# A change to a kernel

A Trainium2 kernel in raw Bass. Each change is traced through the code before it is run; then its result is given, and at the end why.

## The inputs

From the reference program:

~~~python
kernel_name = 'mk_vit_tower_cls_d2_tok_img1024_r4_02f7ba'
~~~

The reference program's inputs, by name, type and shape:

~~~text
x: float32 [64, 64, 64, 3]
cls_tok: float32 [1, 1, 256]
L0_tok_W: float32 [768, 256]
L0_attn_W_qkv: float32 [768, 256]
L0_attn_b_qkv: float32 [768]
L0_attn_W_out: float32 [256, 256]
L0_attn_b_out: float32 [256]
L0_ffn_in_proj_w: float32 [768, 256]
L0_ffn_in_proj_b: float32 [768]
L0_ffn_out_proj_w: float32 [256, 256]
L0_ffn_out_proj_b: float32 [256]
L0_ffn_gate_w: float32 [8, 256]
L0_ffn_gate_b: float32 [8]
L0_ffn_expert_w: float32 [8, 256, 256]
L0_ffn_expert_b: float32 [8, 256]
L0_ffn_ln1_w: float32 [256]
L0_ffn_ln1_b: float32 [256]
L0_ffn_ln2_w: float32 [256]
L0_ffn_ln2_b: float32 [256]
L1_attn_w_gate: float32 [256, 4]
L1_attn_w_q: float32 [256, 128]
L1_attn_w_k: float32 [4, 256, 128]
L1_attn_w_v: float32 [4, 256, 256]
L1_attn_w_gk1: float32 [4, 256, 16]
L1_attn_w_gk2: float32 [4, 16, 128]
L1_attn_b_gk: float32 [4, 128]
L1_attn_w_ks: float32 [256, 128]
L1_attn_w_vs: float32 [256, 256]
L1_attn_w_gk1s: float32 [256, 16]
L1_attn_w_gk2s: float32 [16, 128]
L1_attn_b_gks: float32 [128]
L1_attn_w_g: float32 [256, 256]
L1_attn_w_o: float32 [256, 256]
L1_attn_norm_w: float32 [64]
L1_ffn_Wr: float32 [256, 8]
L1_ffn_Wg: float32 [8, 256, 512]
L1_ffn_Wu: float32 [8, 256, 512]
L1_ffn_Wd: float32 [8, 512, 256]
L1_ffn_Sg: float32 [256, 512]
L1_ffn_Su: float32 [256, 512]
L1_ffn_Sd: float32 [512, 256]
~~~

## The kernel

This version passes the check below. Parts that the changes do not touch are left out, as marked.

~~~python
from contextlib import ExitStack
import concourse.bass as bass
from concourse import mybir
F32 = mybir.dt.float32
BF16 = mybir.dt.bfloat16
U32 = mybir.dt.uint32
ALU = mybir.AluOpType
ACT = mybir.ActivationFunctionType
AX = mybir.AxisListType
B, PATCHES, S = 64, 16, 17
E = 256
KC = E // 128
FEAT = 768
FC = FEAT // 128
# ... lines 15 to 19 left out
H0, D0 = 16, 16
NE0 = 8
H1, DK, DV = 4, 32, 64
MEM, CAP, LOW = 4, 9, 16
# ... lines 24 to 29 left out
QSCALE1 = float(DK) ** -0.5
SLOTS_USED = CAP * SEQS
DECAYS = (PAIRM + 1) * 128
GATES = MEM + 1
# ... lines 34 to 60 left out
PACKS = {
    "tok": [("w_tok", FC * E), ("cls_rows", E)],
    "l0": [("wqk0", KC * 2 * E), ("wv0", KC * E), ("wo0", KC * E), ("bqk0", 4), ("bv0", E), ("bo0", E),
           ("headmask", 2), ("ones_by_half", 64),
           ("wqk1", KC * 2 * E), ("wv1", KC * E), ("wo1", KC * E), ("bqk1", 4), ("bv1", E), ("bo1", E),
           ("rope_cos", E), ("rope_sin", 128)],
    "l0f": [("w_gate0", KC * NE0), ("b_gate0", NE0), ("w_exp0", KC * NE0 * E), ("b_exp0", E),
            ("ln1_w", E), ("ln1_b", E), ("ln2_w", E), ("ln2_b", E)],
    "l1": [("w_gg", KC * (E + MEM)), ("wq", KC * 128), ("wks", KC * 128), ("wvs", KC * E),
           ("wk", KC * MEM * 128), ("wv", KC * MEM * E), ("bgk", DECAYS), ("upto", TOK), ("same", TOK), ("seq9", 1),
           ("iota64", SLOT), ("window_m", MCOLS), ("window_s", DALL - DM), ("hsel", H1),
           ("bmask9", 3 * SEQS), ("bmask17", SEQS), ("w_o", KC * E), ("w_r", KC * NE1), ("norm_w", E)],
}
PACKS["route"] = [("turner", 128), ("tri", TOK), ("ones", 128), ("row_marks", 3 * MARKS), ("eight", NE1), ("step_e", NE1),
# ... lines 75 to 80 stand in the diff
EARLY = sum(w for k, w in ARENA.items() if k != "l1") // EW
FREED = 2
TAIL_TILES = 4
AHEAD = 4
WIDE = FF // 128 * TOK
def view(ap, off, *dims):
    return bass.AP(ap.tensor, ap.offset + off, [list(ap.ap[0])] + [list(d) for d in dims])
PLACES = {
    "pe": {
        "begin_first": (165.5, 414, 568.8, 641, 701.5),
        "front_first": (-440.7, -354.8, -310.1, -260.6, -258.5, -159, -132.9, -109, -77.5, -65.7, -61.1, -5, 20.8, 24.3, 51.7,
                        62.2, 117.2, 160.3, 204, 213.9, 231.6, 247.6, 270.2, 270.2, 309.9, 387.2),
        "back": (-258.9, -258.9, -258.9, -249.8, -233.7, -181.3, -128, -101.8, -30.8, -14.1, 15, 36, 36.6, 39, 41.4,
                 65, 108.8, 118.8, 124, 124, 142.4, 153.1, 196.7, 213.4, 239.1, 259.3),
        "begin": (339.6, 474.3, 523.5, 555.1, 747.1),
        "front": (-516.4, -308.9, -234.9, -226.4, -185, -159.9, -122.1, -20.5, 16.1, 27.5, 41.6, 79.5, 91.3, 161.1,
                  198.9, 220.4, 221.2, 234.4, 278.7, 279.9, 284.8, 311.2, 340.5, 375.7, 402.9, 440.3),
        "route": (298.7, 319.7, 392.8),
# ... lines 99 to 106 left out
        "shared": (-121.4, -121.4, -121.4, -54.4, -37.3, -8.1, 9.9, 43.2, 47.9, 54.9, 66.8, 166.7),
    },
    "act": {
# ... lines 110 to 112 left out
        "back": (-217.1, -210.2, -204.5, -166, -154.9, -154.9, -72.9, -1.5, 28.5, 29.4, 58.3, 58.3, 58.5, 60.5, 89.9,
                 89.9, 102.8, 120.9, 131.6),
        "begin": (224.3, 402.6),
        "front": (-494.3, -214.1, -195.6, -191.8, -175.1, -98.9, 37, 66, 92.8, 105, 105, 111, 115.9, 124.8, 130.9, 137,
                  160.3, 179.6),
        "route": (165.2, 171.6),
# ... lines 119 to 126 left out
        "shared": (-141.8, -72.2, -70.3, -20.1, 10.1, 16.7, 50.8, 73.5),
    },
    "pool": {
        "begin_first": (33.5,),
        "front_first": (-350.7, -256.4, -240.5, -22.7, 75.2, 390.9),
        "back": (-513, -470.7, -288.3, -264.1, -240.7, -228.2, -207.5, -180.9, -152.8, 29.1),
        "begin": (-92,),
        "front": (-423.4, -365.6, -217, -8.4, 83, 197),
        "route": (69.9,),
# ... lines 136 to 140 left out
        "shared": (),
    },
    "dve": {
# ... lines 144 to 146 left out
        "back": (-452.2, -363.3, -300.6, -297.6, -249.6, -204, -176.9, -104.7, -6.2, 44.6, 126.7, 158, 193.8, 231.5,
                 313.7, 324.2),
        "begin": (551.7, 592.3, 707.7, 782),
        "front": (-487.4, -423.5, -387, -300, -250.7, -232.3, -196.9, -144.5, -92.8, 26.4, 56.1, 91.4, 119.4, 128.5,
                  183.9, 226.6, 274.7, 305, 425.2, 427, 438.6, 541.3, 577.4, 637.7, 679.4, 799.5),
        "route": (504.6, 527.9, 619),
# ... lines 153 to 160 left out
        "shared": (-71.4, -58.6, -35, -20, 23, 25.8, 29.6, 87.4, 105.6, 131.5, 170.2, 357.2),
    },
}
class Steps:
    def __init__(self, eng, sem):
        self.eng, self.sem, self.n = eng, sem, 0
    def mark(self, ins):
        ins.then_inc(self.sem, 1)
        self.n += 1
    def wait(self):
        self.eng.wait_ge(self.sem, self.n)
    def end(self):
        self.wait()
        self.eng.sem_clear(self.sem)
# ... lines 175 to 187 left out
def placed(places, half):
    for n, _ in enumerate(half):
        yield places[n]
def all_groups(eng, name, begin, front, back, route, shared, once=lambda: None):
    at = PLACES[name]
    b = lambda u, i, key="begin": placed(at[key], begin(u, i))
    f = lambda u, i, key="front": placed(at[key], front(u, i))
    k = lambda u, i, key="back": placed(at[key], back(u, i))
    r = lambda u, i, key="route": placed(at[key], route(u, i))
    weave(b(0, 0, "begin_first"))
    once()
    weave(f(0, 0, "front_first"), b(1, 0, "begin_first"))
    for i in range(PAIRS - 1):
        weave(in_turn(k(0, i), b(0, i + 1)), f(1, i), r(0, i))
        weave(in_turn(k(1, i), b(1, i + 1)), f(0, i + 1), r(1, i))
    weave(k(0, PAIRS - 1, "back_mid"), f(1, PAIRS - 1, "front_last"), r(0, PAIRS - 1, "route_mid"))
    weave(in_turn(k(1, PAIRS - 1, "back_last"), r(1, PAIRS - 1, "route_last")), placed(at["shared"], shared()))
def tower_kernel(nc, xp_d, packs_d, masks_d, experts_d, xs_d, out_d):
    with ExitStack() as ctx, ExitStack() as phase1:
# ... lines 207 to 210 left out
        def sem(name):
            return ctx.enter_context(nc.semaphore(name))
        PS = [ctx.enter_context(nc.psum_tensor(f"ps{u}", [128, 4, 512], F32)) for u in (0, 1)]
        pack = {"route": keep("pack_route", [128, WIDTH["route"]])}
# ... lines 215 to 221 left out
        for k, w in ARENA.items():
            pack[k] = arena[:, used:used + w]
            used += w
        area = sb("area", [128, AREA])
        pack["gk"] = area[:, 0:WIDTH["gk"]]
        xp = [pack["patches"][:, u * FC * TOK:(u + 1) * FC * TOK] for u in (0, 1)]
        C = {}
        for k, parts in PACKS.items():
            at = 0
            for name, w in parts:
                C[name] = pack[k][:, at:at + w]
# ... lines 233 to 235 left out
        wgk = sb("gate_weights", [128, GATES * KC * 128])
# ... lines 237 to 264 left out
        nbq = [sb(f"minus_bq{k}", [128, KC]) for k in (0, 1)]
# ... lines 266 to 273 left out
        U = [pack["area0"], area]
# ... lines 275 to 292 left out
        x_landed = [sem(f"x_landed{u}") for u in (0, 1)]
        tok_used = [sem(f"tok_used{u}") for u in (0, 1)]
        landed = {k: sem(f"landed_{k}") for k in ("start", "small", "l0", "late")}
        out_stored = sem("out_stored")
        scattered = [sem(f"scattered{u}") for u in (0, 1)]
        xn_free = [sem(f"xn_free{u}") for u in (0, 1)]
        placed_rows = [sem(f"placed_rows{u}") for u in (0, 1)]
        chosen, counted_rows = sem("chosen"), sem("counted_rows")
        x_kept = [sem(f"x_kept{u}") for u in (0, 1)]
        own_r = sem("dve_route_step")
        cleared = sem("rows_cleared")
        (sh_gated, sh_upped, sh_logged, sh_low, sh_sig, sh_inner, sh_downed, sh_added, sh_act, sh_dve) = (sem(n) for n in (
            "sh_gated", "sh_upped", "sh_logged", "sh_low", "sh_sig", "sh_inner", "sh_downed", "sh_added", "sh_act", "sh_dve"))
        w_landed = sem("expert_weights_landed")
        pool_ready = sem("pool_ready")
        own_f = {e: sem(f"{e}_front_step") for e in ("dve", "act")}
        own_b = {e: sem(f"{e}_back_step") for e in ("dve", "act")}
        stats, rstd_ready, norm = (
            {"a": sem(f"{n}_begin"), "f": sem(f"{n}_front"), "b": sem(f"{n}_back")} for n in (
                "stats", "rstd_ready", "norm"))
        turned, turn_copied = ({"a": sem(f"{n}_begin"), "f": sem(f"{n}_front"), "b": sem(f"{n}_back")} for n in (
            "turned", "turn_copied"))
        projected, gate, logits, softmaxed = ({"f": sem(f"{n}_front"), "b": sem(f"{n}_back")} for n in (
            "projected", "gate", "logits", "softmaxed"))
        qkv, q_copied, k_split, v_copied = ([sem(f"{n}_{k}") for k in (0, 1)] for n in (
            "qkv", "q_copied", "k_split", "v_copied"))
        (scores, maxed, exped, p_turned, pt_act, pt_dve, rden, rden_copied, av, attended,
         res_ready, roped, experts, exp_read, c_ready, c_turned, c_copied, bias_ready) = (sem(n) for n in (
# ... lines 321 to 326 stand in the diff
         decays, exponents, sh_exponents, dexped_m, dexped, mem_prod, sh_pairs, a_prod, a_spread, om_prod, om_copied, o_prod, gated,
         rms_ms, rms_ready, gs_ready, gs_scaled, g_copied) = (sem(n) for n in (
            "sh_prod", "vs_prod", "sh_copied", "routed", "counted", "onehot", "weighted", "gathered",
            "xg_copied", "oh_turned", "oh_copied", "qm_prod", "qm_copied", "vm_prod",
            "z_prod", "z_ready", "lned", "sig_in", "sig_out", "decays", "exponents", "sh_exponents", "dexped_m", "dexped", "mem_prod", "sh_pairs",
            "a_prod", "a_spread", "om_prod", "om_copied", "o_prod", "gated", "rms_ms", "rms_ready", "gs_ready", "gs_scaled", "g_copied"))
        def tokens(u, i):
            return LAST_TOK if isinstance(i, int) and (u, i) == (0, 0) else TOK
        def slot(u, i):
            return (2 * i + u - 1) % GROUPS if isinstance(i, int) else 2 * i + u
        def nth(i, k, per_half, u):
            return i * (2 * per_half) + (u * per_half + k + 1)
        sh_e = [AbM[0][:, n * WIDE:(n + 1) * WIDE] for n in (0, 1)]
        sh_h = [vM[0][:, 0:WIDE], vS[0][:, 0:WIDE]]
        LNF, LNB, TF, TC, TB = 2, 2, 3, 3, 3
        ROOTS = 4
        UU = (0, 1)
        block_ctx = ExitStack()
        block = block_ctx.enter_context(nc.Block())
        @block.sync
# ... lines 347 to 357 stand in the diff
            sp.wait_ge(landed["late"], 32)
            for e in range(NE1):
                sp.dma_start(xs_d[e * REGION:(e + 1) * REGION, :].rearrange("(n p) e -> p n e", p=128),
                             view(blank[:], 0, [0, FULL], [1, E + MARKS])).then_inc(cleared, 16)
            sp.dma_start(xs_d[NE1 * REGION:, :], blank[:]).then_inc(cleared, 16)
            for i in range(PAIRS - 1):
                for u in UU:
                    sp.wait_ge(tok_used[u], i + 1)
                    sp.dma_start(xp[u], xp_d[2 * i + 2 + u]).then_inc(x_landed[u], 16)
                for u in UU:
                    sp.wait_ge(scattered[u], i * 32 + 32)
                    sp.sem_inc(xn_free[u], 1)
            sp.wait_ge(stats["a"], nth(PAIRS - 1, 0, 1, 1))
            load_expert = lambda e: sp.dma_start(arena[:, e * EW:(e + 1) * EW], experts_d[:, e * EW:(e + 1) * EW])
            load_expert(0).then_inc(w_landed, 16)
            sp.wait_ge(w_landed, 16)
            sp.wait_ge(norm["b"], nth(PAIRS - 1, 0, LNB, 1))
            for e in range(1, EARLY):
                load_expert(e).then_inc(w_landed, 16)
            sp.wait_ge(dexped_m, nth(PAIRS - 1, 1, PAIRM, 1))
            sp.wait_ge(dexped, nth(PAIRS - 1, 2, SB, 1))
# ... lines 379 to 381 left out
        def _(pe):
            mm, tp = nc.tensor.matmul, nc.tensor.transpose
            pe.wait_ge(landed["start"], 32)
# ... lines 385 to 390 left out
            def gate_product(u, tk, w, n, at=0):
                for c in range(KC):
                    last = mm(PS[u][:tk, 0, 0:FILL_G], xT[u][:, (at + c) * TOK:(at + c) * TOK + tk],
                              view(C[w], c * n, [1, FILL_G]), start=(c == 0), stop=(c == KC - 1))
                return last
            def rows_product(u, tk, bank, w, n, at=0):
                for c in range(KC):
                    last = mm(PS[u][:tk, bank, 0:n], xT[u][:, (at + c) * TOK:(at + c) * TOK + tk],
                              w[:, c * n:(c + 1) * n], start=(c == 0), stop=(c == KC - 1))
                return last
            def v_product(u, tk, k):
                rows_product(u, tk, 2, C[f"wv{k}"], E).then_inc(qkv[k], 1)
            def qk_products(u, tk, k):
                for j in (2, 3, 0, 1):
                    for c in range(KC):
                        w = C[f"wqk{k}"][:, c * 2 * E + j * 128:c * 2 * E + (j + 1) * 128]
                        last = mm(PS[u][:, j // 2, (j % 2) * TOK:(j % 2) * TOK + tk], w,
# ... lines 408 to 413 stand in the diff
                if u == 1:
                    pe.wait_ge(fuse_copied, 1)
                for c in range(FC):
# ... lines 417 to 422 stand in the diff
                yield
                pe.wait_ge(turn_copied["a"], nth(i, 0, 1, u))
                yield
                pe.wait_ge(landed["l0"], 16)
                pe.wait_ge(placed_rows[u], i + 1)
                qk_products(u, TOK, 0)
                yield
                v_product(u, TOK, 0)
            def front(u, i):
                tk = tokens(u, i)
# ... lines 433 to 438 stand in the diff
                        pe.wait_ge(roped, nth(i, 0, 1, u))
                        turn(u, tk, "f", chunks(rr[u], tk), bank=0)
                        yield
                        pe.wait_ge(turn_copied["f"], nth(i, 0, TC, u))
                        v_product(u, tk, 1)
                        yield
                        pe.wait_ge(turn_copied["f"], nth(i, 1, TC, u))
                        qk_products(u, tk, 1)
                    yield
                    pe.wait_ge(landed["small"], 32)
                    pe.wait_ge(q_copied[k], nth(i, 0, 1, u))
                    pe.wait_ge(k_split[k], nth(i, 0, 1, u))
                    for b in range(4):
                        if b == 2:
# ... lines 453 to 455 left out
                        mm(view(PS[u][:tk, b, :], 0, [TOK, 4], [1, tk]), masks[strip, 0:tk],
                           view(masks[strip], (1 + k) * TOK, [0, 4], [1, tk]), start=True, stop=False)
                    for c in range(KC):
                        for b in range(4):
                            strip = slice(32 * b, 32 * b + 32)
                            last = mm(view(PS[u][:tk, b, :], 2 * c * TOK, [TOK, 2], [1, tk]),
# ... lines 462 to 473 left out
                    for c in range(KC):
                        yield
                        pe.wait_ge((pt_act, pt_dve)[c], nth(i, k, 2, u))
                        for half in (0, 1):
                            for q in range(4):
                                hd = 8 * c + 2 * q + half
                                last = mm(PS[u][32 * q:32 * q + 32, 1, c * TOK:c * TOK + tk], C["ones_by_half"][:tk, half * 32:(half + 1) * 32],
# ... lines 481 to 483 left out
                        for half in (0, 1):
                            for q in range(4):
                                hd = 8 * c + 2 * q + half
                                last = mm(PS[u][32 * q:32 * q + 32, 0, c * TOK:c * TOK + tk], vS[u][:tk, hd * 32:(hd + 1) * 32],
# ... lines 488 to 496 left out
                pe.wait_ge(landed["late"], 32)
                pe.wait_ge(turn_copied["f"], nth(i, 2, TC, u))
                gate_product(u, tk, "w_gate0", NE0).then_inc(gate["f"], 1)
                for j in range(4):
# ... lines 501 to 503 left out
                    for c in range(KC):
                        last = mm(PS[u][:tk, 1 + j % 3, :], xT[u][:, c * TOK:c * TOK + tk],
# ... lines 506 to 508 left out
                    if j == 2:
# ... lines 510 to 514 left out
                        mm(PS[u][:tk, 0, 256:512], cT[u][:NE0, :tk], C["b_exp0"][:NE0, :], start=True, stop=True).then_inc(bias_ready, 1)
            def back(u, i):
# ... lines 517 to 521 left out
                pe.wait_ge(landed["late"], 32)
# ... lines 523 to 527 left out
                for n, w in enumerate(("wq", "wks")):
                    for c in range(KC):
                        last = mm(PS[u][:, 2, n * TOK:(n + 1) * TOK], C[w][:, c * 128:(c + 1) * 128], x1[c], start=(c == 0), stop=(c == KC - 1))
                last.then_inc(sh_prod, 1)
                yield
                for c in range(KC):
                    last = mm(PS[u][:TOK, 3, 0:E], x1[c], C["wvs"][:, c * E:(c + 1) * E], start=(c == 0), stop=(c == KC - 1))
# ... lines 535 to 537 left out
                mm(PS[u][:tk, 0, 8:8 + MEM], C["upto"][:tk, :tk], rt[u][:tk, :], start=True, stop=True)
                mm(PS[u][:tk, 0, 12:12 + MEM], C["same"][:tk, :tk], rt[u][:tk, :], start=True, stop=True).then_inc(counted, 1)
# ... lines 540 to 542 left out
                for c in range(KC):
                    last = mm(PS[u][:, 1, c * 256:(c + 1) * 256], xn[u][:tk, c * 128:(c + 1) * 128], OH[u][:tk, :], start=True, stop=True)
# ... lines 545 to 554 left out
                gates = lambda j, c: wgk[:, (j * KC + c) * 128:(j * KC + c + 1) * 128]
                for mp in range(PAIRM):
                    for c in range(KC):
                        for side in (0, 1):
                            m, p = 2 * mp + side, side * SLOT
                            mm(PS[u][p:p + SLOT, 3, mp * 128:(mp + 1) * 128], xg[u][:, c * 256 + m * SLOT:c * 256 + (m + 1) * SLOT],
                               gates(m, c), start=(c == 0), stop=(c == KC - 1), skip_group_check=True)
                for c in range(KC):
                    last = mm(PS[u][:, 3, PAIRM * 128:DECAYS], xTs[u][:, c * 128:(c + 1) * 128], gates(MEM, c), start=(c == 0), stop=(c == KC - 1))
                last.then_inc(z_prod, 1)
                yield
                for c in range(KC):
                    mm(PS[u][:, 1, 0:256], C["wq"][:, c * 128:(c + 1) * 128], xg[u][:, c * 256:(c + 1) * 256], start=(c == 0), stop=(c == KC - 1))
                for m in range(MEM):
                    for c in range(KC):
                        n = min(FILL_G, (MEM - m) * SLOT)
                        last = mm(PS[u][:, 1, 256 + m * SLOT:256 + m * SLOT + n], C["wk"][:, (c * MEM + m) * 128:(c * MEM + m + 1) * 128],
# ... lines 572 to 574 left out
                for m in range(MEM):
                    if m == 2:
                        yield
                    for c in range(KC):
                        p = (m % 2) * SLOT
                        last = mm(PS[u][p:p + SLOT, 2, (m // 2) * E:(m // 2 + 1) * E],
# ... lines 581 to 584 left out
                def mem_exponents(mp):
                    for side in (0, 1):
                        r = slice(side * SLOT, (side + 1) * SLOT)
                        last = mm(PS[u][:, side, 0:MCOLS], lgz[u][r, mp * 128:(mp + 1) * 128], C["window_m"][r, :], start=True, stop=True)
                    last.then_inc(exponents, 1)
                def sh_exponents_of(b, bank):
                    lo, hi = S_BANKS[b]
                    mm(PS[u][:, bank, 0:hi - lo], lgz[u][:TOK + 1, PAIRM * 128:DECAYS], C["window_s"][:TOK + 1, lo - DM:hi - DM],
# ... lines 593 to 608 left out
                for mp in range(PAIRM):
# ... lines 610 to 614 left out
                    for p, steps in enumerate(M_PARTS):
                        at, wide = M_AT[p]
                        for t in steps:
                            for side in (0, 1):
# ... lines 619 to 621 left out
                                last = mm(PS[u][side * SLOT:side * SLOT + wide, 3, col:col + n], U[u][:, e:e + wide],
                                          qMh[u][:, (m * CAP + t) * QH:(m * CAP + t) * QH + n], start=True, stop=True, skip_group_check=True)
                last.then_inc(a_prod, 1)
                for p, steps in enumerate(S_PARTS):
# ... lines 626 to 630 left out
                    for t in steps:
                        n = QH
                        last = mm(PS[u][:wide, 0, t * QH:t * QH + n], U[u][:, at + (t - steps[0]) * wide:at + (t - steps[0] + 1) * wide],
# ... lines 634 to 638 left out
                for mp in range(PAIRM):
                    for hd in range(H1):
                        n = min(FILL_G, E - hd * DV)
                        last = mm(PS[u][:, 1, mp * E + hd * DV:mp * E + hd * DV + n], AbM[u][:, (mp * H1 + hd) * 128:(mp * H1 + hd + 1) * 128],
# ... lines 643 to 648 left out
                for mp in range(PAIRM):
                    mm(PS[u][:tk, 2, 0:E], ohT[u][:, mp * TOK:mp * TOK + tk], oM[u][:, mp * E:(mp + 1) * E],
                       start=(mp == 0), stop=False, skip_group_check=True)
                for hd in range(H1):
                    last = mm(PS[u][:tk, 2, hd * DV:(hd + 1) * DV], AbS[u][:TOK, hd * TOK:hd * TOK + tk],
# ... lines 654 to 661 left out
            def route(u, i):
# ... lines 663 to 671 left out
                mm(PS[u][:tk, 0, 16:16 + NE1], C["tri"][:tk, :tk], both[u][:tk, :], start=True, stop=True)
                mm(PS[u][:, 0, 24:24 + NE1], C["ones"][:tk, :], both[u][:tk, :], start=True, stop=True).then_inc(counted_rows, 1)
            def shared():
                w_up = lambda p, c, f: arena[:, (p * KC + c) * FF + f * 128:(p * KC + c) * FF + (f + 1) * 128]
                def gated(n):
# ... lines 677 to 682 left out
                    for f in range(FF // 128):
                        for c in range(KC):
                            last = mm(PS[0][:, 3 * (n % 2), f * TOK:(f + 1) * TOK], w_up(0, c, f),
                                      xT_all[:, (c * GROUPS + n) * TOK:(c * GROUPS + n + 1) * TOK], start=(c == 0), stop=(c == KC - 1))
                    last.then_inc(sh_gated, 1)
                def upped(n):
                    if n >= 1:
                        pe.wait_ge(sh_inner, n)
                    for f in range(FF // 128):
                        for c in range(KC):
                            last = mm(PS[0][:, 1, f * TOK:(f + 1) * TOK], w_up(1, c, f),
                                      xT_all[:, (c * GROUPS + n) * TOK:(c * GROUPS + n + 1) * TOK], start=(c == 0), stop=(c == KC - 1))
                    last.then_inc(sh_upped, 1)
                def downed(n):
# ... lines 697 to 699 left out
                    for f in range(FF // 128):
                        last = mm(PS[0][:TOK, 2, 0:E], sh_h[n % 2][:, f * TOK:(f + 1) * TOK],
                                  arena[:, 2 * KC * FF + f * E:2 * KC * FF + (f + 1) * E], start=(f == 0), stop=(f == FF // 128 - 1))
                    last.then_inc(sh_downed, 1)
                yield
                gated(0)
                yield
                upped(0)
                for n in range(1, TAIL_TILES):
                    yield
                    gated(n)
                    yield
                    downed(n - 1)
                    yield
# ... lines 714 to 735 stand in the diff
            def softmax_exp(u, tk, half, value, n, dst):
                act.wait_ge(logits[half], value)
                A(dst[u][:tk, 0:n], d8[u][:tk, 0:n], ACT.Exp, accum_out=ssum[u][:tk, :]).then_inc(softmaxed[half], 1)
            def copy_q(u, tk, i, k):
                yield
                act.wait_ge(qkv[k], nth(i, k + 1, 3, u))
                for n in (0, 1):
                    last = A(qT[u][:, n * TOK:n * TOK + tk], PS[u][:, 0, n * TOK:n * TOK + tk],
                             ACT.Identity, bias=nbq[k][:, n:n + 1], scale=-float(D0) ** -0.5)
                last.then_inc(q_copied[k], 1)
            def begin(u, i):
                yield
                copy_turn(u, "a", nth(i, 0, 1, u)).then_inc(turn_copied["a"], 1)
                yield from copy_q(u, TOK, i, 0)
            def front(u, i):
                tk = tokens(u, i)
                own = Steps(act, own_f["act"])
                for k in (0, 1):
                    if k == 1:
                        yield
                        copy_turn(u, "f", nth(i, 0, TF, u)).then_inc(turn_copied["f"], 1)
                        yield
                        act.wait_ge(x_kept[u], i + 1)
                        copy_turn(u, "f", nth(i, 1, TF, u), bank=0, to=2).then_inc(turn_copied["f"], 1)
                        yield from copy_q(u, tk, i, 1)
                    for b in range(4):
                        yield
                        act.wait_ge(maxed, nth(i, 4 * k + b, 8, u))
                        for hd in range(4 * b, 4 * b + 4):
                            last = A(dA[u][:tk, hd * TOK:hd * TOK + tk], PS[u][:tk, hd // 4, (hd % 4) * TOK:(hd % 4) * TOK + tk],
                                     ACT.Exp, scale=-1.0, bias=mxh[u][:tk, hd:hd + 1])
# ... lines 767 to 770 left out
                    A(view(pT[u][:tk], 0, [4 * TOK, 2], [TOK, 4], [1, tk]), view(PS[u][:tk, 0, :], 0, *turned_heads), ACT.Copy).then_inc(pt_act, 1)
# ... lines 772 to 776 left out
                    A(rd, rd, ACT.Exp, scale=-1.0).then_inc(rden_copied, 1)
# ... lines 778 to 783 left out
                A(cT[u][:NE0, :], PS[u][:NE0, 0, 128:128 + TOK], ACT.Copy).then_inc(c_copied, 1)
                own.end()
            def back(u, i):
# ... lines 787 to 789 left out
                def sigmoid_parts(g, dst):
                    own.mark(A(dst, g, ACT.Abs))
                    own.wait()
                    own.mark(A(dst, dst, ACT.Exp, scale=-1.0))
# ... lines 794 to 800 left out
                A(view(xTs[u][:], 0, [128, KC], [SEQS, S], [1, seqs]), view(PS[u][:, 3, :], 0, [TOK, KC], [1, S], [S, seqs]),
                  ACT.Copy).then_inc(by_step, 1)
# ... lines 803 to 806 left out
                A(gs[u][:tk, :], PS[u][:tk, 1, 0:E], ACT.Copy).then_inc(g_copied, 1)
                yield
                act.wait_ge(sh_prod, nth(i, 0, 1, u))
                A(qS[u][:], PS[u][:, 2, 0:TOK], ACT.Copy, scale=QSCALE1)
                A(kS[u][:], PS[u][:, 2, TOK:2 * TOK], ACT.Copy).then_inc(sh_copied, 1)
                yield
                act.wait_ge(vs_prod, nth(i, 0, 1, u))
                A(vsh[u][:TOK, :], PS[u][:TOK, 3, 0:E], ACT.Copy).then_inc(sh_copied, 1)
# ... lines 815 to 819 left out
                A(xg[u][:], PS[u][:, 1, :], ACT.Copy).then_inc(xg_copied, 1)
                yield
                act.wait_ge(oh_turned, nth(i, 0, 1, u))
                A(ohT[u][:], PS[u][:, 3, 0:PAIRM * TOK], ACT.Copy).then_inc(oh_copied, 1)
                yield
                act.wait_ge(qm_prod, nth(i, 0, 1, u))
                A(qM[u][:], PS[u][:, 1, 0:256], ACT.Copy, scale=QSCALE1)
                A(kM[u][:], PS[u][:, 1, 256:512], ACT.Copy).then_inc(qm_copied, 1)
# ... lines 828 to 831 left out
                own.mark(A(az[u], az[u], ACT.Exp, scale=-1.0))
# ... lines 833 to 836 left out
                A(vM[u][:], PS[u][:, 2, :], ACT.Copy).then_inc(qm_copied, 1)
                def mem_exp(mp):
                    act.wait_ge(exponents, nth(i, mp, PAIRM, u))
                    for side in (0, 1):
                        m = 2 * mp + side
                        last = A(U[u][:, m * MCOLS:(m + 1) * MCOLS], PS[u][:, side, 0:MCOLS], ACT.Exp, scale=1.0 / GATE_NORM)
                    last.then_inc(dexped_m, 1)
                def sh_exp(b, bank):
                    lo, hi = S_BANKS[b]
                    act.wait_ge(sh_exponents, nth(i, b, SB, u))
                    A(U[u][:, lo:hi], PS[u][:, bank, 0:hi - lo], ACT.Exp, scale=1.0 / GATE_NORM).then_inc(dexped, 1)
# ... lines 848 to 859 left out
                A(oM[u][:], PS[u][:, 1, :], ACT.Copy).then_inc(om_copied, 1)
# ... lines 861 to 863 left out
            def route(u, i):
                tk = tokens(u, i)
                yield
                copy_turn(u, "b", nth(i, 2, TB, u), bank=1, to=2).then_inc(turn_copied["b"], 1)
                yield
                softmax_exp(u, tk, "b", nth(i, 1, 2, u), NE1, pr)
            def shared():
                for n in range(TAIL_TILES):
                    e, g = sh_e[n % 2], PS[0][:, 3 * (n % 2), 0:WIDE]
                    yield
                    act.wait_ge(sh_gated, n + 1)
                    A(e, g, ACT.Abs).then_inc(sh_act, 1)
                    act.wait_ge(sh_act, 2 * n + 1)
                    A(e, e, ACT.Exp, scale=-1.0).then_inc(sh_act, 1)
                    act.wait_ge(sh_act, 2 * n + 2)
                    A(e, e, ACT.Ln, bias=1.0).then_inc(sh_logged, 1)
                    yield
# ... lines 881 to 890 stand in the diff
            G = nc.gpsimd
            for u in UU:
                G.memset(vS[u][:], 0.0)
                G.memset(lg4[u][:], FAR)
                G.memset(AbM[u][:], 0.0)
                G.memset(AbS[u][:], 0.0)
            G.memset(roots[:], -0.5)
            for u in UU:
                G.memset(xTs[u][:], 0.0)
            G.memset(blank[:, 0:E], 0.0).then_inc(pool_ready, 1)
            G.memset(held[:], -1.0).then_inc(pool_ready, 1)
            pool.wait_ge(landed["start"], 32)
            for n, t in enumerate((blank, *xn_row)):
                G.tensor_copy(t[:, E:], C["row_marks"][:, n * MARKS:(n + 1) * MARKS]).then_inc(pool_ready, 1)
            for u in UU:
                pool.sem_inc(xn_free[u], 1)
                pool.sem_inc(placed_rows[u], 1)
                pool.sem_inc(x_kept[u], 1)
            pool.wait_ge(pool_ready, 5)
            def inverse_root(u, tk, half, value):
                pool.wait_ge(stats[half], value)
                G.tensor_tensor(rstd[u][:tk, :], ve[u][:tk, :], roots[:tk, 0:1], ALU.pow).then_inc(rstd_ready[half], 1)
            def begin(u, i):
                yield
                inverse_root(u, TOK, "a", nth(i, 0, 1, u))
            def front(u, i):
                tk = tokens(u, i)
                for k in (0, 1):
                    yield
                    pool.wait_ge(landed["l0"], 16)
# ... lines 921 to 926 stand in the diff
                    inverse_root(u, tk, "f", nth(i, k, ROOTS, u))
                yield
                inverse_root(u, tk, "f", nth(i, 2, ROOTS, u))
                yield
                inverse_root(u, tk, "f", nth(i, 3, ROOTS, u))
            def back(u, i):
                tk = tokens(u, i)
                yield
                pool.wait_ge(onehot, nth(i, 0, 1, u))
                G.tensor_tensor(view(OHw[u][:tk], 0, [SLOT, MEM], [1, SLOT]), view(OH[u][:tk], 0, [SLOT, MEM], [1, SLOT]),
                                view(w2[u][:tk], 0, [1, MEM], [0, SLOT]), ALU.mult).then_inc(weighted, 1)
                yield
                pool.wait_ge(landed["late"], 32)
                pool.wait_ge(sh_copied, nth(i, 0, 2, u))
# ... lines 941 to 953 left out
                pool.wait_ge(landed["late"], 32)
# ... lines 955 to 961 left out
            def route(u, i):
# ... lines 963 to 974 left out
            all_groups(pool, "pool", begin, front, back, route, lambda: ())
        @block.vector
        def _(dve):
# ... lines 978 to 980 left out
            dve.wait_ge(landed["start"], 32)
# ... lines 982 to 993 left out
                own.wait()
                dve.wait_ge(rstd_ready["f"], value)
                return STT(dst[u][:tk, :], src[u][:tk, :], rstd[u][:tk, :], C[b][:tk, :], ALU.mult, ALU.add)
            def two_largest(own, u, tk, half, n, x):
                own.wait()
                own.mark(V.max(mx8[u][:tk, :], x[u][:tk, :]))
                own.wait()
                TS(d8[u][:tk, 0:n], x[u][:tk, 0:n], mx8[u][:tk, 0:1], None, ALU.subtract).then_inc(logits[half], 1)
                own.mark(V.max_index(ix[u][:tk, :], mx8[u][:tk, :], x[u][:tk, :]))
                own.wait()
                own.mark(V.tensor_copy(ixf[u][:tk, :], ix[u][:tk, 0:2]))
                own.wait()
            def inverse_sum(own, u, tk, half, value):
                dve.wait_ge(softmaxed[half], value)
# ... lines 1008 to 1014 stand in the diff
                               C[f"bqk{k}"][:, 2 + c:3 + c], view(C["headmask"], 0, [1, 2], [0, tk]), ALU.add, ALU.mult)
                last.then_inc(k_split[k], 1)
            def copy_v(u, tk, i, k):
                yield
                dve.wait_ge(qkv[k], nth(i, 2 - 2 * k, 3, u))
                pairs = [2 * D0, 8], [D0, 2], [1, D0]
                TT(view(vS[u][:tk], 0, [64, 8], [48, 2], [1, D0]), view(PS[u][:tk, 2, :], 0, *pairs),
                   view(C[f"bv{k}"][:tk], 0, *pairs), ALU.add).then_inc(v_copied[k], 1)
            def begin(u, i):
                own = Steps(dve, own_b["dve"])
                yield
                dve.wait_ge(tok_used[u], i + 1)
                own.mark(TT(h[u][:TOK, :], PS[u][:TOK, 2, 0:E], C["cls_rows"][:TOK, :], ALU.add))
# ... lines 1028 to 1034 left out
            def front(u, i):
# ... lines 1036 to 1038 left out
                for k in (0, 1):
# ... lines 1040 to 1051 left out
                    dve.wait_ge(av, nth(i, k, 2, u))
                    dve.wait_ge(rden_copied, nth(i, k, 2, u))
                    TT(view(xT[u][:], 0, [TOK, KC], [1, tk]), view(PS[u][:, 0, :], 0, [TOK, KC], [1, tk]), view(rdT[u][:], 0, [TOK, KC], [1, tk]),
                       ALU.mult).then_inc(attended, 1)
                    yield
                    dve.wait_ge(projected["f"], nth(i, k, 2, u))
                    dve.wait_ge(res_ready, nth(i, k, 2, u))
                    dst = (h, xn)[k]
                    if k == 1:
                        dve.wait_ge(xn_free[u], i + 1)
                    mark(TT(dst[u][:tk, :], PS[u][:tk, 1, 0:E], hb[u][:tk, :], ALU.add))
                    statistics(own, u, tk, "f", dst)
                    if k == 0:
                        yield
# ... lines 1066 to 1071 stand in the diff
                        wait()
                        TT(view(rr[u][:tk], 0, [2, 128]), view(rq[u][:tk], 0, [2, 128]), view(rr[u][:tk], 0, [2, 128]), ALU.subtract)
                        TT(view(rr[u][:tk], 1, [2, 128]), view(rq[u][:tk], 1, [2, 128]), view(rr[u][:tk], 1, [2, 128]), ALU.add).then_inc(roped, 1)
                    else:
                        yield
                        dve.wait_ge(landed["late"], 32)
                        weighted_norm(own, u, tk, nth(i, 1, ROOTS, u), xn, xa, "ln1_w", "ln1_b").then_inc(norm["f"], 1)
                yield
                dve.wait_ge(gate["f"], nth(i, 0, 1, u))
                mark(TT(lg[u][:tk, :], PS[u][:tk, 0, 0:NE0], C["b_gate0"][:tk, :], ALU.add))
                two_largest(own, u, tk, "f", NE0, lg)
                mark(TS(c0[u][:tk, :], C["eight"][:tk, :], ixf[u][:tk, 0:1], None, ALU.is_equal))
                wait()
                mark(STT(c1[u][:tk, :], C["eight"][:tk, :], ixf[u][:tk, 1:2], c0[u][:tk, :], ALU.is_equal, ALU.add))
# ... lines 1086 to 1117 left out
            def back(u, i):
# ... lines 1119 to 1149 left out
                dve.wait_ge(landed["late"], 32)
                dve.wait_ge(counted, nth(i, 0, 1, u))
                mark(TS(t9[u][:tk, :], PS[u][:tk, 0, 12:16], -float(SLOTS_USED), 0.0, ALU.add, ALU.max))
# ... lines 1153 to 1222 left out
            def route(u, i):
# ... lines 1224 to 1244 left out
                TS(xn_row[u][:, ROW:ROW + 1], xn_row[u][:, ROW:ROW + 1], float((slot(u, i) - slot(u, i - 1)) * TOK) if isinstance(i, int) else float(2 * TOK), None, ALU.add)
# ... lines 1246 to 1256 left out
                mark(STT(row_f[u][:tk, :], ixf[u][:tk, :], float(REGION), row_f[u][:tk, :], ALU.mult, ALU.add))
# ... lines 1258 to 1260 left out
            def shared():
# ... lines 1262 to 1275 left out
            all_groups(dve, "dve", begin, front, back, route, shared)
# ... lines 1277 to 1279 left out
def expert_phase(nc, ctx, PS, C, arena, w_landed, h_all, xT_all, held, xn_last, row_last, placed_last, shared_added, scattered, out_stored, experts_d, xs_d, out_d):
    def sb(name, shape, dt=F32):
        return ctx.enter_context(nc.sbuf_tensor(name, shape, dt))
    def sem(name):
        return ctx.enter_context(nc.semaphore(name))
# ... lines 1285 to 1292 left out
    tables = sem("tables")
    row_landed, y_stored = [sem(f"row_landed{n}") for n in range(AHEAD)], [sem(f"y_stored{u}") for u in (0, 1)]
    (r_turned, r_copied, gated, upped, logged, lowered, sigmoided, multiplied, inner, i_turned, i_copied, downed, y_copied,
     dstep, astep) = (sem(n) for n in (
        "r_turned", "r_copied", "tile_gated", "upped", "logged", "lowered", "sigmoided", "multiplied", "inner", "i_turned",
        "i_copied", "downed", "y_copied", "dve_link", "act_link"))
    row_marked = sem("row_marked")
    UU = (0, 1)
# ... lines 1301 to 1303 left out
    TILE = [("shared", n) for n in range(SHARED)] + [("routed", j) for j in range(TILES)]
# ... lines 1305 to 1310 left out
    def is_shared(t):
        return 0 <= t < ALL and TILE[t][0] == "shared"
# ... lines 1313 to 1320 left out
    def _(sp):
        def load(j):
            if j >= AHEAD:
                sp.wait_ge(row_marked, j - AHEAD + 1)
            at = sp.value_load(tru[0:1, j:j + 1], min_val=0, max_val=NE1 * REGION)
            sp.dma_start(xs[j % AHEAD][:], xs_d[bass.ds(at, 128), :]).then_inc(row_landed[j % AHEAD], 16)
        sp.wait_ge(shared_added, TAIL_TILES)
        for g in range(GROUPS):
            sp.dma_start(out_d[g * TOK:g * TOK + rows_of(g), :], h_all[:rows_of(g), g, :]).then_inc(out_stored, 16)
        sp.wait_ge(tables, 1)
        for u in UU:
            sp.wait_ge(scattered[u], PAIRS * 32)
# ... lines 1333 to 1336 left out
        for u in UU:
            sp.wait_ge(y_stored[u], (ALL - u + 1) // 2 * 16)
    @block.tensor
    def _(pe):
        mm, tp = nc.tensor.matmul, nc.tensor.transpose
# ... lines 1342 to 1348 left out
        def up(p, t, e_at):
            u, j = t % 2, TILE[t][1]
            if routed(t):
                pe.wait_ge(r_copied, j + 1)
                for c in range(KC):
                    last = mm(PS[u][:, 1 + p, :], xsT[u][:, c * 128:(c + 1) * 128],
                              view(arena[:], e_at + (p * KC + c) * FF, [1, FF]), start=(c == 0), stop=(c == KC - 1))
            else:
                first, n = tokens_of(j)
                for f in range(BANKS):
                    for c in range(KC):
                        at = c * GROUPS * TOK + first
                        last = mm(PS[u][:, 1 + p, f * 128:f * 128 + n], arena[:, (p * KC + c) * FF + f * 128:(p * KC + c) * FF + (f + 1) * 128],
# ... lines 1362 to 1371 left out
        def down(t, e_at):
            u, j = t % 2, TILE[t][1]
            if routed(t):
# ... lines 1375 to 1377 left out
                for c in range(BANKS):
                    last = mm(PS[u][:, 0, 256:512], hmT[u][:, c * 128:(c + 1) * 128],
                              view(arena[:], e_at + 2 * KC * FF + c * E, [1, E]), start=(c == 0), stop=(c == BANKS - 1))
            else:
# ... lines 1382 to 1385 left out
                for f in range(BANKS):
                    last = mm(PS[u][:n, 3, 0:E], hm[u][:, f * 128:f * 128 + n],
# ... lines 1388 to 1416 left out
    def _(act):
        A = nc.scalar.activation
# ... lines 1419 to 1422 left out
        def log_part(t):
            e = inner_of(t, eg[t % 2][:])
            act.wait_ge(astep, 2 * t + 1)
            A(e, e, ACT.Exp, scale=-1.0).then_inc(astep, 1)
# ... lines 1427 to 1432 left out
        def copy_inner(t):
            act.wait_ge(i_turned, TILE[t][1] + 1)
            A(hmT[t % 2][:], PS[t % 2][:, 3, :], ACT.Copy).then_inc(i_copied, 1)
        def copy_y(t):
# ... lines 1437 to 1440 left out
            if routed(t):
                act.wait_ge(row_marked, j + 1)
                A(y[t % 2][:], PS[t % 2][:, 0, 256:512], ACT.Copy, scale=weight[:, j:j + 1]).then_inc(y_copied, 1)
            else:
                n = tokens_of(j)[1]
                A(y[t % 2][:n, :], PS[t % 2][:n, 3, 0:E], ACT.Copy).then_inc(y_copied, 1)
# ... lines 1447 to 1461 left out
    def _(pool):
# ... lines 1463 to 1480 left out
    def _(dve):
# ... lines 1482 to 1494 left out
        link(TS(moved[T, :], nt[T, :], -128.0, float(REGION), ALU.mult, ALU.add))
# ... lines 1496 to 1502 left out
        link(TS(trf[T, :], trf[T, :], float(NE1 * REGION), None, ALU.min))
        link(V.tensor_copy(tru[T, :], trf[T, :]))
        link(TS(tno[T, :], tef[T, :], float(NE1 - 1), None, ALU.min))
        link(TS(tef[T, :], tno[T, :], 1.0, float(EW), ALU.add, ALU.mult))
# ... lines 1507 to 1538 left out
def _pack_arrays(inp, np):
# ... lines 1540 to 1552 left out
    w = inp["L0_attn_W_qkv"].reshape(H0, 3, D0, E)
    bq = inp["L0_attn_b_qkv"].reshape(H0, 3, D0)
    q, k, v = (w[:, j].reshape(E, E).T for j in range(3))
    strips = np.arange(H0).reshape(4, 2, 2).transpose(1, 0, 2).reshape(-1)
    by_strip = (strips[:, None] * D0 + np.arange(D0)).reshape(-1)
# ... lines 1558 to 1562 left out
    a["ones_by_half"] = row((np.arange(64) % 32 // D0 == half).astype(f))
    a["headmask"] = (np.arange(128)[:, None] // D0 % 2 == np.arange(2)[None]).astype(f)
# ... lines 1565 to 1569 left out
    inv = (1.0 / 10000.0 ** (np.arange(0, D0, 2, dtype=f) / f(D0))).astype(f)
# ... lines 1571 to 1584 left out
    a["wgk1T"], a["wgk2"] = gk1.transpose(2, 0, 1).reshape(LOW, -1), gk2.transpose(1, 0, 2).reshape(LOW, -1)
# ... lines 1586 to 1628 left out
    for k, parts in PACKS.items():
# ... lines 1630 to 1637 left out
def kernel(**inputs):
# ... lines 1639 to 1660 left out
    for n, (shared, routed) in enumerate((("Sg", "Wg"), ("Su", "Wu"))):
        w = np.concatenate([inp[f"L1_ffn_{shared}"][None], inp[f"L1_ffn_{routed}"]])
# ... lines 1663 to 1670 left out
    tower_kernel(nc, aps["in_patches"], {k: aps[f"in_{k}"] for k in PACKS}, aps["in_masks"], aps["in_experts"], xs_d, out)
    r = run(nc, [arrays], core_ids=[0])
    return r.results[0]["out_0_dram"].reshape(B, S, E)
~~~

## The check

Each version is built for the chip and then run in the instruction-level simulator with its race detector on. The run must end, and the outputs must be finite and agree with the reference within bounds. A version can fail by a data race, a semaphore race, a deadlock, NaN or inf, wrong values, a read of memory that it has not written, or a refusal by the build. The simulator fills memory that was never written with NaN and refuses most reads of bytes that still belong to an earlier tile.

## Change 1, to the kernel above

~~~diff
--- before.py
+++ after.py
@@ -75,6 +75,7 @@
                   ("fills", FULL), ("tile_no", TILES), ("tile_row", TILES)]
 PACKS["gk"] = [("wgk1T", GATES * E), ("wgk2", GATES * 128)]
 WIDTH = {k: sum(w for _, w in v) for k, v in PACKS.items()}
+L0_SPLIT = sum(w for _, w in PACKS["l0"][:8])
 SLOTS = 1 + NE1
 ARENA = {"tok": WIDTH["tok"], "patches": 2 * FC * TOK, "l0": WIDTH["l0"], "l0f": WIDTH["l0f"], "area0": AREA,
          "l1": WIDTH["l1"]}
@@ -321,6 +322,7 @@
             "scores", "maxed", "exped", "p_turned", "pt_act", "pt_dve", "rden", "rden_copied", "av", "attended", "res_ready", "roped", "experts", "exp_read", "c_ready", "c_turned",
             "c_copied", "bias_ready"))
         bias_scaled = sem("bias_scaled")
+        landed["l0b"] = sem("landed_l0b")
         by_step, q_spread, fused, fuse_copied = (sem(n) for n in ("by_step", "q_spread", "fused", "fuse_copied"))
         (sh_prod, vs_prod, sh_copied, routed, counted, onehot, weighted, gathered, xg_copied, oh_turned,
          oh_copied, qm_prod, qm_copied, vm_prod, z_prod, z_ready, lned, sig_in, sig_out,
@@ -347,11 +349,12 @@
         def _(sp):
             sp.dma_start(pack["route"][:], packs_d["route"]).then_inc(landed["start"], 16)
             sp.dma_start(pack["tok"], packs_d["tok"]).then_inc(landed["start"], 16)
-            for u in UU:
-                sp.dma_start(xp[u], xp_d[u]).then_inc(x_landed[u], 16)
+            sp.dma_start(xp[0], xp_d[0]).then_inc(x_landed[0], 16)
             sp.dma_start(pack["gk"][:LOW, :], packs_d["gk"][:LOW, :]).then_inc(landed["small"], 16)
+            sp.dma_start(pack["l0"][:, 0:L0_SPLIT], packs_d["l0"][:, 0:L0_SPLIT]).then_inc(landed["l0"], 16)
             sp.dma_start(masks[:], masks_d).then_inc(landed["small"], 16)
-            sp.dma_start(pack["l0"], packs_d["l0"]).then_inc(landed["l0"], 16)
+            sp.dma_start(pack["l0"][:, L0_SPLIT:], packs_d["l0"][:, L0_SPLIT:]).then_inc(landed["l0b"], 16)
+            sp.dma_start(xp[1], xp_d[1]).then_inc(x_landed[1], 16)
             for k in ("l0f", "l1"):
                 sp.dma_start(pack[k], packs_d[k]).then_inc(landed["late"], 16)
             sp.wait_ge(pool_ready, 3)
@@ -408,6 +411,13 @@
                                   xT[u][:, (2 * k + c) * TOK:(2 * k + c) * TOK + tk], start=(c == 0), stop=(c == KC - 1))
                     if j % 2:
                         last.then_inc(qkv[k], 1)
+            def fuse_gates():
+                pe.wait_ge(landed["small"], 32)
+                for n in range(GATES * KC):
+                    j, c = divmod(n, KC)
+                    last = mm(PS[1][:, n // 4, n % 4 * 128:(n % 4 + 1) * 128], C["wgk1T"][:LOW, j * E + c * 128:j * E + (c + 1) * 128],
+                              C["wgk2"][:LOW, j * 128:(j + 1) * 128], start=True, stop=True)
+                last.then_inc(fused, 1)
             def begin(u, i):
                 yield
                 pe.wait_ge(x_landed[u], i * 16 + 16)
@@ -417,6 +427,8 @@
                     last = mm(PS[u][:TOK, 2, 0:E], xp[u][:, c * TOK:(c + 1) * TOK], C["w_tok"][:, c * E:(c + 1) * E],
                               start=(c == 0), stop=(c == FC - 1))
                 last.then_inc(tok_used[u], 1)
+                if (u, i) == (0, 0):
+                    fuse_gates()
                 yield
                 pe.wait_ge(norm["a"], nth(i, 0, 1, u))
                 turn(u, TOK, "a", chunks(xa[u], TOK))
@@ -433,6 +445,7 @@
                 for k in (0, 1):
                     if k == 1:
                         yield
+                        pe.wait_ge(landed["l0b"], 16)
                         pe.wait_ge(norm["f"], nth(i, 0, LNF, u))
                         turn(u, tk, "f", chunks(xa[u], tk))
                         yield
@@ -714,22 +727,15 @@
                     upped(n)
                 yield
                 downed(TAIL_TILES - 1)
-            def once():
-                pe.wait_ge(landed["small"], 32)
-                for n in range(GATES * KC):
-                    j, c = divmod(n, KC)
-                    last = mm(PS[1][:, n // 4, n % 4 * 128:(n % 4 + 1) * 128], C["wgk1T"][:LOW, j * E + c * 128:j * E + (c + 1) * 128],
-                              C["wgk2"][:LOW, j * 128:(j + 1) * 128], start=True, stop=True)
-                last.then_inc(fused, 1)
-            all_groups(pe, "pe", begin, front, back, route, shared, once)
+            all_groups(pe, "pe", begin, front, back, route, shared)
         @block.scalar
         def _(act):
             A = nc.scalar.activation
             nc.scalar.preload_act_table_set("natural_log_exp_and_others")
-            act.wait_ge(landed["l0"], 16)
-            for k in (0, 1):
-                A(nbq[k][:], C[f"bqk{k}"][:, 0:KC], ACT.Copy, scale=-float(D0) ** -0.5).then_inc(bias_scaled, 1)
-            act.wait_ge(bias_scaled, 2)
+            act.wait_ge(fused, 1)
+            for b in range(2):
+                A(wgk[:, b * 512:(b + 1) * 512], PS[1][:, b, :], ACT.Copy)
+            A(wgk[:, 1024:GATES * KC * 128], PS[1][:, 2, 0:GATES * KC * 128 - 1024], ACT.Copy).then_inc(fuse_copied, 1)
             def copy_turn(u, half, value, bank=3, to=0):
                 act.wait_ge(turned[half], value)
                 return A(xT[u][:, to * TOK:(to + 2) * TOK], PS[u][:, bank, 0:2 * TOK], ACT.Copy)
@@ -881,10 +887,11 @@
                     act.wait_ge(sh_low, n + 1)
                     A(e, e, ACT.Exp).then_inc(sh_sig, 1)
             def once():
-                act.wait_ge(fused, 1)
-                for b in range(2):
-                    A(wgk[:, b * 512:(b + 1) * 512], PS[1][:, b, :], ACT.Copy)
-                A(wgk[:, 1024:GATES * KC * 128], PS[1][:, 2, 0:GATES * KC * 128 - 1024], ACT.Copy).then_inc(fuse_copied, 1)
+                act.wait_ge(landed["l0"], 16)
+                act.wait_ge(landed["l0b"], 16)
+                for k in (0, 1):
+                    A(nbq[k][:], C[f"bqk{k}"][:, 0:KC], ACT.Copy, scale=-float(D0) ** -0.5).then_inc(bias_scaled, 1)
+                act.wait_ge(bias_scaled, 2)
             all_groups(act, "act", begin, front, back, route, shared, once)
         @block.gpsimd
         def _(pool):
@@ -921,6 +928,7 @@
                     if k == 0:
                         pool.wait_ge(norm["a"], nth(i, 0, 1, u))
                     else:
+                        pool.wait_ge(landed["l0b"], 16)
                         pool.wait_ge(norm["f"], nth(i, 0, LNF, u))
                     G.tensor_tensor(hb[u][:tk, :], (h, xa)[k][u][:tk, :], C[f"bo{k}"][:tk, :], ALU.add).then_inc(res_ready, 1)
                     yield
@@ -1008,7 +1016,7 @@
                 own.mark(V.reciprocal(rsum[u][:tk, :], ssum[u][:tk, :]))
             def split_keys(u, tk, i, k):
                 yield
-                dve.wait_ge(landed["l0"], 16)
+                dve.wait_ge(landed["l0b" if k else "l0"], 16)
                 dve.wait_ge(qkv[k], nth(i, k, 3, u))
                 for c in range(KC):
                     last = STT(view(kPT[u], 2 * c * TOK, [TOK, 2], [1, tk]), view(PS[u][:, 1, :], c * TOK, [0, 2], [1, tk]),
@@ -1066,6 +1074,7 @@
                         dve.wait_ge(rstd_ready["f"], nth(i, 0, ROOTS, u))
                         normalize(u, tk, "f", h, xa)
                         dve.wait_ge(norm["f"], nth(i, 0, LNF, u))
+                        dve.wait_ge(landed["l0b"], 16)
                         TT(rq[u][:tk, :], xa[u][:tk, :], C["rope_cos"][:tk, :], ALU.mult)
                         TT(view(rr[u][:tk], 0, [2, 128]), view(xa[u][:tk], 1, [2, 128]), C["rope_sin"][:tk, :], ALU.mult)
                         mark(TT(view(rr[u][:tk], 1, [2, 128]), view(xa[u][:tk], 0, [2, 128]), C["rope_sin"][:tk, :], ALU.mult))
~~~

### Trace

**Step 1. The diff, hunk by hunk.**
1. `L0_SPLIT` is the summed width of the first eight entries of `PACKS["l0"]`.
2. New semaphore `landed["l0b"]`.
3. SP queue: the `l0` load becomes two DMAs, columns `[0, L0_SPLIT)` on `landed["l0"]` and the rest on `landed["l0b"]`. `xp[1]` now loads after them.
4. PE gains `fuse_gates()`: ten products into `PS[1]` banks 0 to 2, incrementing `fused`.
5. PE `begin` calls it after the token product when `(u, i) == (0, 0)`.
6. PE `front`, k = 1, waits on `landed["l0b"]`.
7. PE `once` is dropped. On ACT, the `wgk` copies move ahead of `all_groups`, where the `nbq` scaling used to stand.
8. ACT `once` now holds the `nbq` scaling, with waits on `l0`, `l0b` and `bias_scaled`.
9. Pool `front` k = 1, DVE `split_keys` and the DVE rope code wait on `l0b`.

**Step 2. The split column.** The first eight names are `wqk0, wv0, wo0, bqk0, bv0, bo0, headmask, ones_by_half`. The second part holds `wqk1, wv1, wo1, bqk1, bv1, bo1, rope_cos, rope_sin`. Width of the first part: 2·2·256 + 2·256 + 2·256 + 4 + 256 + 256 + 2 + 64 = 2630 columns. The two DMAs cover columns 0 to 2629 and 2630 onward, with no gap or overlap. Each semaphore gets one increment of 16 and every wait on it is for 16, so one DMA alone meets each wait.

**Step 3. The remaining load semaphores.** `landed["small"]` still receives two increments, from `gk` and `masks`, and its waits are for 32, which needs both whole. `x_landed[1]` gets its first 16 from the moved DMA, and the later SP loop waits for `tok_used[u]` before refilling `xp[u]`. Does moving `xp[1]` let anything read it early? `begin` has `pe.wait_ge(x_landed[u], i * 16 + 16)`, which for (1, 0) is 16. That closes it.

**Step 4. `fuse_gates` on PE.** `GATES * KC` is 5·2 = 10. n = 0 gives bank 0, columns 0–127; n = 4 gives bank 1, columns 0–127; n = 9 gives bank 2, columns 128–255. Each has `start=True, stop=True`, so no group stays open across the others. Operands come from `C["wgk1T"]` and `C["wgk2"]`, covered by `pe.wait_ge(landed["small"], 32)` inside the function. The next PE writer of `PS[1]` bank 2 is `begin(1, 0)`, which has `if u == 1: pe.wait_ge(fuse_copied, 1)`. The increment sits on the last product, and the Trainium skill's tensor-engine page states that matmuls complete in program order, so `fused` at 1 covers all ten.

**Step 5. Can the new start of ACT hang?** ACT first executes `act.wait_ge(fused, 1)`. PE reaches `fused` after `start`, `x_landed[0]` and `small`, all incremented by SP loads that precede any SP wait on compute. The printed PE lines before `fuse_gates` wait on nothing from ACT; lines 385 to 390 are left out. The copies read banks 0 and 1 whole and 1280 − 1024 = 256 columns of bank 2, exactly what was written. No cycle shows.

**Step 6. Where is `nbq` written, and who reads it first?** The removed block at the head of the ACT program was `act.wait_ge(landed["l0"], 16)`, the two `A(nbq[k][:], ...)` and `act.wait_ge(bias_scaled, 2)`. All of it ran before `all_groups`. It now lives in `once`. The order in `all_groups` is:

`weave(b(0, 0, "begin_first"))`
`once()`
`weave(f(0, 0, "front_first"), b(1, 0, "begin_first"))`

So the whole of ACT `begin(0, 0)` is woven before `once()`. What does it contain? First a `yield`, then `copy_turn(u, "a", ...)`, then `yield from copy_q(u, TOK, i, 0)`. `copy_q` waits on `qkv[0]` and issues, for n = 0 and 1, `ACT.Identity, bias=nbq[k][:, n:n + 1]` with k = 0.

Could part of `begin` be left over for the second weave? The call passes only that one generator, and the third line makes a new one for u = 1. The printed places `"begin": (224.3, 402.6)` have two entries, matching the two steps of ACT `begin`, copy and `copy_q`. The body of `weave` is left out, but no later call takes the (0, 0) generator again, and without its `q_copied` increment the front of (0, 0) on PE could not pass `pe.wait_ge(q_copied[k], ...)`.

**Step 7. Does any other line fill `nbq[0]` first?** It is a fresh `sb(f"minus_bq{k}", [128, KC])`. The printed lines write it in only one place, the scaling in `once`. The Pool memsets cover `vS`, `lg4`, `AbM`, `AbS`, `roots`, `xTs`, `blank` and `held`, not `nbq`. ACT executes in strict queue order, so the two Identity activations of (0, 0) read `nbq[0]` before the write that follows them. They read 128 × 2 words never written, filled with NaN. Those land in `qT[0]`, then in the scores and the softmax of group (0, 0).

**Step 8. The waits that precede that read.** `qkv[0]` depends on the first half of `l0` having landed, but that brings only `bqk0`, not its scaled copy. `bias_scaled` is not waited on before `copy_q`. Nothing closes the suspicion.

**Step 9. The other readers of the second half, briefly.** Pool `bo1` follows the new `l0b` wait. DVE `rope_cos` and `rope_sin` follow theirs, and `bqk1` in `split_keys(k=1)` waits on `l0b`. PE `wqk1`, `wv1` and `wo1` sit after the k = 1 wait. `bv1` is read by DVE after a product that PE made behind its own `l0b` wait. ACT reads `bqk1` after `l0b` in `once`. All of these hold.

**Step 10. Later users of `nbq`.** After `once`, the wait `act.wait_ge(bias_scaled, 2)` precedes `begin(1, 0)` and the k = 1 `copy_q`. Only group (0, 0), k = 0, is unprotected.

**Step 11. Weighing.** The DMA split, the early fusion and the added waits trace cleanly. The move of the bias scaling into `once` puts it behind its first consumer on the same in-order engine, on every schedule. The forecast is a failure at the first `copy_q` on ACT, as a read of never-written `nbq[0]`; its NaN would otherwise spread through the attention of group (0, 0), so a report as NaN is the nearest alternative.

Verdict before the run: it reads memory that it has not written, or goes out of bounds (chance of passing: 3 in 100).

### Result

The version read memory that it had not written, or went out of bounds.

~~~text
RuntimeError: Attempt to read data for sbuf tensor minus_bq0 (id: 86) accessed memory that's uninitialized
~~~

## Trying a fix

Steps 6 and 7 found this fault: `minus_bq0` is the tensor behind `nbq[0]`, which `copy_q` of `begin(0, 0)` reads before `once()` writes it. Only `nbq[1]` needs `landed["l0b"]`; `bqk0` arrives with `landed["l0"]`, so `nbq[0]` can be scaled before `all_groups`.

~~~diff
--- before.py
+++ after.py
@@ -737,4 +737,7 @@
                 A(wgk[:, b * 512:(b + 1) * 512], PS[1][:, b, :], ACT.Copy)
             A(wgk[:, 1024:GATES * KC * 128], PS[1][:, 2, 0:GATES * KC * 128 - 1024], ACT.Copy).then_inc(fuse_copied, 1)
+            act.wait_ge(landed["l0"], 16)
+            A(nbq[0][:], C["bqk0"][:, 0:KC], ACT.Copy, scale=-float(D0) ** -0.5).then_inc(bias_scaled, 1)
+            act.wait_ge(bias_scaled, 1)
             def copy_turn(u, half, value, bank=3, to=0):
                 act.wait_ge(turned[half], value)
@@ -888,8 +891,6 @@
                     A(e, e, ACT.Exp).then_inc(sh_sig, 1)
             def once():
-                act.wait_ge(landed["l0"], 16)
                 act.wait_ge(landed["l0b"], 16)
-                for k in (0, 1):
-                    A(nbq[k][:], C[f"bqk{k}"][:, 0:KC], ACT.Copy, scale=-float(D0) ** -0.5).then_inc(bias_scaled, 1)
+                A(nbq[1][:], C["bqk1"][:, 0:KC], ACT.Copy, scale=-float(D0) ** -0.5).then_inc(bias_scaled, 1)
                 act.wait_ge(bias_scaled, 2)
             all_groups(act, "act", begin, front, back, route, shared, once)
~~~

`nbq[0]` is now written and awaited before `begin(0, 0)`, and `nbq[1]` before the first front. `bias_scaled` still reaches 2, with its first increment awaited at 1. The new early wait needs only the first `l0` load, which no compute wait precedes on the SP queue, so it adds no cycle. The remaining risk is a second fault hidden by the first, such as a left-out reader of the split pack or of `PS[1]`; the printed readers are covered. Chance of passing: 90 in 100.

The patched version passed the check.

The run confirms that scaling `nbq[0]` ahead of `all_groups` removes the uninitialized read and that no second fault stops the check; the patched version was not run on a chip. The patch cures the fault and keeps the split load and early fusion. ACT now waits for `landed["l0"]` before its first `copy_turn`, as it did before the change. By the printed code, the same lines could instead stand between that `copy_turn` and `copy_q` in `begin(0, 0)`.

## Why change 1 failed

The deciding rule is the code's own emission order, with the Trainium skill's page on PSUM giving ScalarE a strict FIFO queue: a write queued behind its reader on one engine cannot serve it, on any schedule. A wait on `qkv[0]` shows that PE's products finished, not that the bias was scaled.

Before the change, the scaling of both biases and `act.wait_ge(bias_scaled, 2)` stood ahead of `all_groups`.

A chip would be harmed too (not run): the activations would add whatever SBUF held as bias, and the query values of group (0, 0) would be wrong unless that happened to equal the scaled bias.

The trace in hindsight. The forecast was right. Step 6 decided it, and step 7 supported it by finding no other printed writer of `nbq`. The result settles the alternative left open in step 11: the simulator stopped at the read, so the NaN spread described in step 7 was not reached. Step 5 rested partly on left-out PE lines and step 6 on the unseen body of `weave`; the message agrees with step 6, and the patched version passes with the early fusion that step 5 cleared.

To carry over. When a change moves a one-time setup write into a hook called between phases, list every reader of that buffer. Check in the driver that the hook is emitted before the first reader on the same engine queue, and that a wait on the write's completion (or, on the same engine, an explicit drain) comes before each reader, those on other engines included.
